# A change to a kernel

A Trainium2 kernel in Tile for eight cores. Each change is traced through the code before it is run; then its result is given, and at the end why.

## The inputs

From the reference program:

~~~python
kernel_name = 'mk_adaln_d1_jaxref_r4_17a8f1'
_drawn_inputs = setup_float32
def setup_float32(seed: int=0):
    np.random.seed(seed)
    _w = jnp.asarray
    def _L0_attn_setup():
        import jax, jax.numpy as jnp
        import numpy as np
        B, S, D_MODEL, D_K = (4, 512, 256, 1)
        D_QKV = D_MODEL * D_K
        MASK_NEG = -9000000000000000.0
        def _scaled_dot_product_attention(q, k, v):
            d_k = k.shape[-1]
            scores = jnp.einsum('bqd,bkd->bqk', q, k) / jnp.sqrt(jnp.float32(d_k))
            scores = jnp.triu(scores, k=0)
            scores = jnp.where(scores == 0, MASK_NEG, scores)
            attn = jax.nn.softmax(scores, axis=-1)
            return jnp.einsum('bqk,bkd->bqd', attn, v)
        key = jax.random.key(0)
        kx, kw = jax.random.split(key)
        x = jax.random.normal(kx, (B, S, D_MODEL), dtype=jnp.float32)
        W = jax.random.normal(kw, (D_MODEL, 3 * D_QKV), dtype=jnp.float32) * (1.0 / np.sqrt(D_MODEL))
        return {'x': x, 'W': W}
    _L0_attn_in = _L0_attn_setup()
    def _L0_ffn_setup():
        import jax, jax.numpy as jnp
        import numpy as np
        TOP_K = 2
        key = jax.random.key(0)
        k1, k2, k3, k4, k5 = jax.random.split(key, 5)
        B, S, D, F, E = (2, 256, 256, 512, 8)
        return {'x': jax.random.normal(k1, (B, S, D), dtype=jnp.float32), 'router_kernel_DE': jax.random.normal(k2, (D, E), dtype=jnp.float32) * 0.02, 'kernel_gating_EDF': jax.random.normal(k3, (E, D, F), dtype=jnp.float32) * 0.02, 'kernel_up_EDF': jax.random.normal(k4, (E, D, F), dtype=jnp.float32) * 0.02, 'kernel_down_EFD': jax.random.normal(k5, (E, F, D), dtype=jnp.float32) * 0.02}
    _L0_ffn_in = _L0_ffn_setup()
    _L0_c = _w((lambda *s: np.random.randn(*s).astype(np.float32) * 0.05)(4, 256))
    _L0_wmod = _w((lambda *s: np.random.randn(*s).astype(np.float32) * 0.05)(256, 6 * 256) * 256 ** (-0.5))
    _d = {'L0_attn_x': _L0_attn_in['x'], 'L0_attn_W': _L0_attn_in['W'], 'L0_ffn_router_kernel_DE': _L0_ffn_in['router_kernel_DE'], 'L0_ffn_kernel_gating_EDF': _L0_ffn_in['kernel_gating_EDF'], 'L0_ffn_kernel_up_EDF': _L0_ffn_in['kernel_up_EDF'], 'L0_ffn_kernel_down_EFD': _L0_ffn_in['kernel_down_EFD'], 'L0_c': _L0_c, 'L0_wmod': _L0_wmod}
    _x0 = _d['L0_attn_x']
    _d['L0_attn_x'] = jax.random.normal(jax.random.fold_in(jax.random.key(0), 1), (4, 1024, 256), dtype=_x0.dtype)
    del _x0
    return _d
def setup_float32(seed=0):
    import zlib
    import numpy as np
    out = dict(_drawn_inputs(seed))
    spreads = {}
    factors = {'L0_ffn_router_kernel_DE': 8.0,
     'L0_ffn_kernel_gating_EDF': 8.0,
     'L0_ffn_kernel_up_EDF': 8.0,
     'L0_ffn_kernel_down_EFD': 8.0}
    for name, (base, spread) in spreads.items():
        noise = np.random.default_rng([zlib.crc32(name.encode()), seed]).standard_normal(out[name].shape)
        drawn = base * np.exp(spread * noise) if base else spread * noise
        out[name] = jnp.asarray(drawn.astype(out[name].dtype))
    for name, factor in factors.items():
        out[name] = (out[name] * factor).astype(out[name].dtype)
    return out
def setup_inputs():
    return {k: jnp.asarray(v).astype(jnp.bfloat16) for k, v in setup_float32(0).items()}
~~~

## The kernel

This version passes the check below.

~~~python
import concourse.bass as bass
import concourse.tile as tile
from concourse import mybir
from concourse.masks import make_identity
BF = mybir.dt.bfloat16
F32 = mybir.dt.float32
U32 = mybir.dt.uint32
ALU = mybir.AluOpType
ACT = mybir.ActivationFunctionType
AX = mybir.AxisListType
NEG = -9.0e15
CAP = 96
def input_shard_spec():
    return {
        "L0_attn_x": (("core_a", "core_b"), None, None),
        "L0_c": (("core_a", "core_b"), None),
    }
def kernel(tc, ins, outs):
    nc = tc.nc
    x = ins["L0_attn_x"]
    W = ins["L0_attn_W"]
    R = ins["L0_ffn_router_kernel_DE"]
    Kg = ins["L0_ffn_kernel_gating_EDF"]
    Ku = ins["L0_ffn_kernel_up_EDF"]
    Kd = ins["L0_ffn_kernel_down_EFD"]
    cin = ins["L0_c"]
    Wm = ins["L0_wmod"]
    out = outs[0]
    pid = nc.partition_id()
    half = pid % 2
    ET = mybir.EngineType
    with (
        tc.sbuf_pool(name="const", bufs=1) as cp,
        tc.sbuf_pool(name="work", bufs=2) as wp,
        tc.psum_pool(name="ps", bufs=4) as pp,
        tc.psum_pool(name="ps2", bufs=2) as pp2,
    ):
        xk = cp.tile([128, 4, 2, 256], BF, name="xk")
        xv = x[0].rearrange("(t p two) d -> p t two d", p=128, two=2)
        cT = cp.tile([128, 2], BF, name="cT")
        Wmt = cp.tile([128, 2, 1536], BF, name="Wmt")
        Wmv = Wm.rearrange("(t p) f -> p t f", p=128)
        Wt = cp.tile([128, 2, 768], BF, name="Wt")
        Wv_ = W.rearrange("(t p) f -> p t f", p=128)
        nc.sync.dma_start(out=xk[:, 2:4], in_=xv[:, 2:4])
        with nc.allow_non_contiguous_dma(reason="small column load"):
            nc.scalar.dma_start(out=cT[:], in_=cin[0].rearrange("(t p) -> p t", p=128))
        nc.sync.dma_start(out=Wt[:, :, 0:512], in_=Wv_[:, :, 0:512])
        nc.sync.dma_start(out=Wmt[:, :, 0:512], in_=Wmv[:, :, 0:512])
        nc.sync.dma_start(out=xk[:, 0:2], in_=xv[:, 0:2])
        nc.sync.dma_start(out=Wmt[:, :, 512:768], in_=Wmv[:, :, 512:768])
        nc.sync.dma_start(out=Wt[:, :, 512:768], in_=Wv_[:, :, 512:768])
        nc.sync.dma_start(out=Wmt[:, :, 768:1536], in_=Wmv[:, :, 768:1536])
        Rt = cp.tile([128, 2, 8], BF, name="Rt")
        nc.sync.dma_start(out=Rt[:], in_=R.rearrange("(t p) e -> p t e", p=128))
        Kgt = cp.tile([128, 8, 2, 512], BF, name="Kgt")
        Kut = cp.tile([128, 8, 2, 512], BF, name="Kut")
        Kdt = cp.tile([128, 8, 4, 256], BF, name="Kdt")
        for e in range(8):
            nc.sync.dma_start(out=Kgt[:, e], in_=Kg[e].rearrange("(t p) f -> p t f", p=128))
            nc.sync.dma_start(out=Kut[:, e], in_=Ku[e].rearrange("(t p) f -> p t f", p=128))
            nc.sync.dma_start(out=Kdt[:, e], in_=Kd[e].rearrange("(t p) f -> p t f", p=128))
        nc.scalar.preload_act_table_set("natural_log_exp_and_others")
        wz = cp.tile([128, 512], BF, name="wz")
        nc.vector.memset(wz[:], 0.0)
        eps = cp.tile([128, 1], F32, name="eps")
        nc.vector.memset(eps[:], 1e-5)
        ident = cp.tile([128, 128], BF, name="ident")
        make_identity(nc, ident[:])
        tri = cp.tile([128, 130], BF, name="tri")
        nc.gpsimd.memset(tri[:], 0.0)
        nc.gpsimd.affine_select(
            out=tri[:], in_=tri[:], pattern=[[1, 130]], compare_op=ALU.is_ge,
            fill=NEG, base=-1, channel_multiplier=-1,
        )
        identf = cp.tile([128, 128], F32, name="identf")
        make_identity(nc, identf[:])
        cumL = cp.tile([128, 128], BF, name="cumL")
        nc.gpsimd.memset(cumL[:], 1.0)
        nc.gpsimd.affine_select(
            out=cumL[:], in_=cumL[:], pattern=[[1, 128]], compare_op=ALU.is_gt,
            fill=0.0, base=0, channel_multiplier=-1,
        )
        onesb = cp.tile([128, 128], BF, name="onesb")
        nc.gpsimd.memset(onesb[:], 1.0)
        io8 = cp.tile([128, 8], F32, name="io8")
        nc.gpsimd.iota(io8[:], pattern=[[1, 8]], base=0, channel_multiplier=0, allow_small_or_imprecise_dtypes=True)
        ioS = cp.tile([128, CAP], BF, name="ioS")
        nc.gpsimd.iota(ioS[:], pattern=[[1, CAP]], base=1, channel_multiplier=0, allow_small_or_imprecise_dtypes=True)
        nhalf = cp.tile([128, 8], F32, name="nhalf")
        nc.gpsimd.memset(nhalf[:], -0.5)
        ecst = cp.tile([128, 16], F32, name="ecst")
        nc.gpsimd.memset(ecst[:], 2.718281828459045)
        sc = cp.tile([128, 2], F32, name="sc")
        scb = cp.tile([128, 2], BF, name="scb")
        scB = cp.tile([128, 2, 128], BF, name="scB")
        modc = cp.tile([128, 8], F32, name="modc")
        SA, CA, SB, CB = 0, 2, 4, 6
        def mod_pe(gs):
            ps = pp.tile([128, 512], F32, name="modc_ps", tag="mm")
            for m, g in enumerate(gs):
                for dt in range(2):
                    for kt in range(2):
                        nc.tensor.matmul(
                            ps[:, m * 2 + dt : m * 2 + dt + 1],
                            lhsT=Wmt[:, kt, g * 256 + dt * 128 : g * 256 + dt * 128 + 128],
                            rhs=scb[:, kt : kt + 1], start=(kt == 0), stop=(kt == 1),
                        )
            return ps
        st1 = cp.tile([128, 4, 6], F32, name="st1")
        rs1 = cp.tile([128, 4, 2], F32, name="rs1")
        n1 = cp.tile([128, 4, 2, 256], BF, name="n1")
        nT = cp.tile([128, 2, 4, 256], BF, name="nT")
        def bn1(t):
            nc.vector.bn_stats(out=st1[:, t], in_=xk[:, t].rearrange("p j d -> p d j"))
        def rstd1(t0):
            sv6 = st1[:, t0 : t0 + 2].rearrange("p t (j k) -> p t j k", k=3)
            nc.scalar.activation(out=rs1[:, t0 : t0 + 2], in_=sv6[:, :, :, 2], func=ACT.Ln, bias=eps[:], scale=1.0 / 256)
            nc.scalar.activation(out=rs1[:, t0 : t0 + 2], in_=rs1[:, t0 : t0 + 2], func=ACT.Exp, scale=-0.5)
        def norm1(t, eng=None):
            for j in range(2):
                (eng or nc.vector).tensor_scalar(out=n1[:, t, j], in0=xk[:, t, j], scalar1=st1[:, t, 3 * j + 1 : 3 * j + 2],
                                        scalar2=rs1[:, t, j : j + 1], op0=ALU.subtract, op1=ALU.mult)
        def nT_pe(g):
            tps = []
            for dt in range(2):
                tp = pp.tile([128, 512], BF, name="tp", tag="mm")
                for jj in range(4):
                    nc.tensor.transpose(tp[:, jj * 128 : jj * 128 + 128],
                                        n1[:, 2 * g + jj // 2, jj % 2, dt * 128 : dt * 128 + 128], ident[:])
                tps.append(tp)
            return tps
        def nT_ev(g, tps):
            for dt in range(2):
                dst = nT[:, dt, 2 * g : 2 * g + 2].rearrange("p a b -> p (a b)")
                if dt == 0:
                    nc.scalar.copy(out=dst, in_=tps[dt][:])
                else:
                    nc.vector.tensor_copy(out=dst, in_=tps[dt][:])
        wT = cp.tile([128, 2, 2, 256], BF, name="wT")
        cas = cp.tile([128, 2], F32, name="cas")
        sab = cp.tile([128, 2], BF, name="sab")
        M1 = cp.tile([128, 2, 256], BF, name="M1")
        q0 = cp.tile([128, 2], BF, name="q0")
        g0c = cp.tile([128, 2], F32, name="g0c")
        GT = cp.tile([128, 2, 4, 128], BF, name="GT")
        mask = cp.tile([128, 256], BF, name="mask")
        def G_pe(g):
            gps = []
            for d2 in range(2):
                gp = pp.tile([128, 512], F32, name="gps", tag="mm")
                for d1 in range(2):
                    nc.tensor.matmul(gp[:, 0:256], lhsT=M1[:, d1, d2 * 128 : d2 * 128 + 128],
                                     rhs=nT[:, d1, 2 * g : 2 * g + 2, bass.ds(half * 128, 128)],
                                     start=(d1 == 0), stop=(d1 == 1))
                gps.append(gp)
            return gps
        def G_ev(g, gps):
            for d2 in range(2):
                dst = GT[:, d2, 2 * g : 2 * g + 2].rearrange("p a b -> p (a b)")
                src = gps[d2][:, 0:256]
                if d2 == 0:
                    nc.scalar.activation(out=dst, in_=src, func=ACT.Identity, scale=modc[:, CA + d2 : CA + d2 + 1],
                                         bias=g0c[:, d2 : d2 + 1])
                else:
                    nc.vector.tensor_scalar(out=dst, in0=src, scalar1=modc[:, CA + d2 : CA + d2 + 1],
                                            scalar2=g0c[:, d2 : d2 + 1], op0=ALU.mult, op1=ALU.add)
        gab = cp.tile([128, 512], F32, name="gab")
        gw = cp.tile([128, 256], F32, name="gw")
        gsv = cp.tile([128, 512], F32, name="gsv")
        gbr = cp.tile([128, 256], F32, name="gbr")
        def gate_pe(g):
            gp = pp.tile([128, 512], F32, name="gp", tag="mm")
            for kt in range(2):
                nc.tensor.matmul(gp[:, 0:256], lhsT=scB[:, kt], rhs=Wmt[:, kt, g * 256 : g * 256 + 256],
                                 start=(kt == 0), stop=(kt == 1))
            if g == 2:
                for dt in range(2):
                    nc.tensor.matmul(gp[:, 256:512], lhsT=saB[:, dt], rhs=Wt[:, dt, 512:768],
                                     start=(dt == 0), stop=(dt == 1))
                nc.scalar.copy(out=gsv[:], in_=gp[:])
                return gsv
            nc.scalar.copy(out=gbr[:], in_=gp[:, 0:256])
            return gbr
        def gate_ev(k, gp, part=None):
            dst = gab[:, k * 256 : k * 256 + 256]
            if part in (None, 0):
                nc.vector.tensor_scalar(out=gw[:], in0=gp[:, 0:256], scalar1=0.0, scalar2=-1.0e30, op0=ALU.is_lt,
                                        op1=ALU.mult)
            if part in (None, 1):
                nc.vector.scalar_tensor_tensor(out=gw[:], in0=gp[:, 0:256], scalar=0.25, in1=gw[:], op0=ALU.max, op1=ALU.add)
            if part in (None, 2):
                nc.vector.scalar_tensor_tensor(out=dst, in0=gp[:, 0:256], scalar=-0.25, in1=gw[:], op0=ALU.min, op1=ALU.max)
        Wv = cp.tile([128, 2, 256], BF, name="Wv")
        sv = cp.tile([128, 256], F32, name="sv")
        xr = cp.tile([128, 4, 256], F32, name="xr")
        saB = cp.tile([128, 2, 128], BF, name="saB")
        Rf = cp.tile([128, 2, 8], F32, name="Rf")
        Rc = cp.tile([128, 2, 8], F32, name="Rc")
        bR = cp.tile([128, 8], F32, name="bR")
        sbB = cp.tile([128, 2, 128], F32, name="sbB")
        o256 = cp.tile([128, 128], F32, name="o256")
        nc.gpsimd.memset(o256[:], 1.0 / 256.0)
        def sv_ev(sv_ps):
            nc.vector.tensor_tensor(out=sv[:], in0=sv_ps[:, 256:512], in1=gab[:, 0:256], op=ALU.mult)
            for t in (2, 3, 0, 1):
                nc.gpsimd.tensor_tensor(out=xr[:, t], in0=xk[:, t, bass.ds(half, 1), :].squeeze(1), in1=sv[:], op=ALU.add)
        def Wv_ev():
            for dt in range(2):
                nc.vector.scalar_tensor_tensor(out=Wv[:, dt], in0=Wt[:, dt, 512:768], scalar=modc[:, CA + dt : CA + dt + 1],
                                               in1=gab[:, 0:256], op0=ALU.mult, op1=ALU.mult)
        def router_pool():
            nc.gpsimd.tensor_copy(out=Rf[:], in_=Rt[:])
            nc.gpsimd.tensor_tensor(out=Rc[:], in0=Rf[:], in1=modc[:, CB : CB + 2].unsqueeze(2).to_broadcast([128, 2, 8]),
                                    op=ALU.mult)
            nc.gpsimd.tensor_copy(out=sbB[:], in_=modc[:, SB : SB + 2].unsqueeze(2).to_broadcast([128, 2, 128]))
        def router_pe():
            r_ps = pp.tile([128, 512], F32, name="r_ps", tag="mm")
            for dt in range(2):
                nc.tensor.matmul(r_ps[:, 0:8], lhsT=o256[:], rhs=Rc[:, dt], start=(dt == 0), stop=(dt == 1))
            for dt in range(2):
                nc.tensor.matmul(r_ps[:, 8:16], lhsT=sbB[:, dt], rhs=Rf[:, dt], start=(dt == 0), stop=(dt == 1))
            return r_ps
        def router_ev(r_ps):
            nc.vector.tensor_tensor(out=Rc[:], in0=Rc[:], in1=r_ps[:, 0:8].unsqueeze(1).to_broadcast([128, 2, 8]),
                                    op=ALU.subtract)
            nc.vector.tensor_copy(out=bR[:], in_=r_ps[:, 8:16])
        PT = cp.tile([128, 8, 512], BF, name="PT")
        rsum = cp.tile([128, 4], F32, name="rsum")
        x2 = cp.tile([128, 4, 256], F32, name="x2")
        UT = cp.tile([128, 2, 512], BF, name="UT")
        nTf = nT[:].rearrange("p a t k -> p a (t k)")
        def S_pe(t):
            nk = 1024 - 256 * t
            S = pp2.tile([128, 1024], F32, name="S", tag="S")
            for c0 in range(0, nk, 512):
                cw = min(512, nk - c0)
                for kt in range(2):
                    nc.tensor.matmul(S[:, c0 : c0 + cw], lhsT=GT[:, kt, t],
                                     rhs=nTf[:, kt, 256 * t + c0 : 256 * t + c0 + cw],
                                     start=(kt == 0), stop=(kt == 1 and c0 > 0))
                if c0 == 0:
                    nc.tensor.matmul(S[:, 0:256], lhsT=ident[:], rhs=mask[:], start=False, stop=True)
            return S
        def S_max(t, S):
            nk = 1024 - 256 * t
            nm = wp.tile([128, 1], F32, name="nm", bufs=4)
            nc.vector.tensor_reduce(out=nm[:], in_=S[:, 0:nk], axis=AX.X, op=ALU.max, negate=True)
            return nm
        def S_exp(t, S, nm):
            nk = 1024 - 256 * t
            P = wp.tile([128, 1024], BF, name="P")
            sm = wp.tile([128, 1], F32, name="sm", bufs=4)
            nc.scalar.activation(out=P[:, 0:nk], in_=S[:, 0:nk], func=ACT.Exp, bias=nm[:], scale=1.0, accum_out=sm[:])
            return P, sm
        def PT_pe(t, P, j0):
            nk = 1024 - 256 * t
            jn = min(4, nk // 128 - j0)
            tp = pp.tile([128, 512], BF, name="tpP", tag="mm")
            for jj in range(jn):
                nc.tensor.transpose(tp[:, jj * 128 : jj * 128 + 128], P[:, (j0 + jj) * 128 : (j0 + jj) * 128 + 128], ident[:])
            return tp, jn
        def PT_ev(t, j0, r, eng):
            tp, jn = r
            o = PT[:, 2 * t + j0 : 2 * t + j0 + jn, t * 128 : t * 128 + 128]
            i = tp[:, 0 : jn * 128].rearrange("p (a b) -> p a b", b=128)
            if eng == "v":
                nc.vector.tensor_copy(out=o, in_=i)
            else:
                nc.scalar.copy(out=o, in_=i)
        def rsum_ev(t, sm):
            nc.vector.reciprocal(rsum[:, t : t + 1], sm[:])
        def U_pe(g):
            ups = []
            js = [j for j in range(7, 4 * g + 1, -1)] + [4 * g + 1, 4 * g]
            for dt in range(2):
                up = pp.tile([128, 512], F32, name="ups", tag="mm")
                for i, j in enumerate(js):
                    w = 256 if j >= 4 * g + 2 else 128
                    nc.tensor.matmul(up[:, 0:w], lhsT=n1[:, j // 2, j % 2, dt * 128 : dt * 128 + 128],
                                     rhs=PT[:, j, 256 * g : 256 * g + w], start=(i == 0), stop=(i == len(js) - 1))
                ups.append(up)
            return ups
        def U_ev(g, ups):
            for dt in range(2):
                nc.scalar.copy(out=UT[:, dt, 256 * g : 256 * g + 256], in_=ups[dt][:, 0:256])
        def O_pe(g):
            ops = pp.tile([128, 512], F32, name="ops", tag="mm")
            for i in range(2):
                t = 2 * g + i
                for dt in range(2):
                    nc.tensor.matmul(ops[:, i * 256 : i * 256 + 256], lhsT=UT[:, dt, t * 128 : t * 128 + 128],
                                     rhs=Wv[:, dt], start=(dt == 0), stop=(dt == 1))
            return ops
        def O_ev(g, ops):
            for i in range(2):
                t = 2 * g + i
                nc.vector.scalar_tensor_tensor(out=x2[:, t], in0=ops[:, i * 256 : i * 256 + 256],
                                               scalar=rsum[:, t : t + 1], in1=xr[:, t], op0=ALU.mult, op1=ALU.add)
        st = {}
        def route(g, on_act):
            x2g = x2[:, 2 * g : 2 * g + 2]
            xT = cp.tile([128, 2, 256], F32, name=f"xT_{g}")
            tps = []
            for dt in range(2):
                tp = pp.tile([128, 512], F32, name="tp2", tag="mm")
                for i in range(2):
                    nc.tensor.transpose(tp[:, i * 128 : i * 128 + 128], x2[:, 2 * g + i, dt * 128 : dt * 128 + 128], identf[:])
                tps.append(tp)
            s6 = cp.tile([128, 6], F32, name=f"s6_{g}")
            nc.vector.bn_stats(out=s6[:], in_=x2g.rearrange("p j d -> p d j"))
            rs = cp.tile([128, 2], F32, name=f"rs_{g}")
            var = s6[:].rearrange("p (j k) -> p j k", k=3)[:, :, 2]
            if not on_act:
                nc.vector.tensor_scalar(out=rs[:], in0=var, scalar1=1.0 / 256, scalar2=1e-5, op0=ALU.mult, op1=ALU.add)
                nc.gpsimd.tensor_tensor(out=rs[:], in0=rs[:], in1=nhalf[:, 0:2], op=ALU.pow)
            nc.scalar.copy(out=xT[:, 0], in_=tps[0][:, 0:256])
            nc.vector.tensor_copy(out=xT[:, 1], in_=tps[1][:, 0:256])
            if on_act:
                nc.scalar.activation(out=rs[:], in_=var, func=ACT.Ln, bias=eps[:], scale=1.0 / 256)
                nc.scalar.activation(out=rs[:], in_=rs[:], func=ACT.Exp, scale=-0.5)
            n2b = cp.tile([128, 2, 256], BF, name=f"n2b_{g}")
            for i in range(2):
                nc.gpsimd.tensor_scalar(out=n2b[:, i], in0=x2[:, 2 * g + i], scalar1=s6[:, 3 * i + 1 : 3 * i + 2],
                                        scalar2=rs[:, i : i + 1], op0=ALU.subtract, op1=ALU.mult)
            yield 0
            lg_ps = pp.tile([128, 512], F32, name="lg_ps", tag="mm")
            for i in range(2):
                for dt in range(2):
                    nc.tensor.matmul(lg_ps[:, i * 8 : i * 8 + 8], lhsT=xT[:, dt, i * 128 : i * 128 + 128], rhs=Rc[:, dt],
                                     start=(dt == 0), stop=(dt == 1))
            lg = cp.tile([128, 2, 8], F32, name=f"lg_{g}")
            mx = cp.tile([128, 2, 8], F32, name=f"mx_{g}")
            ix = cp.tile([128, 2, 8], U32, name=f"ix_{g}")
            for i in range(2):
                nc.vector.scalar_tensor_tensor(out=lg[:, i], in0=lg_ps[:, i * 8 : i * 8 + 8], scalar=rs[:, i : i + 1],
                                               in1=bR[:], op0=ALU.mult, op1=ALU.add)
            for i in range(2):
                nc.vector.max(out=mx[:, i], in_=lg[:, i])
            dl = cp.tile([128, 2, 8], F32, name=f"dl_{g}")
            nc.vector.tensor_tensor(out=dl[:], in0=mx[:], in1=mx[:, :, 0:1].to_broadcast([128, 2, 8]), op=ALU.subtract)
            pe = cp.tile([128, 2, 8], F32, name=f"pe_{g}")
            if on_act:
                nc.scalar.activation(out=pe[:], in_=dl[:], func=ACT.Exp)
            else:
                nc.gpsimd.tensor_tensor(out=pe[:].rearrange("p a b -> p (a b)"), in0=ecst[:],
                                        in1=dl[:].rearrange("p a b -> p (a b)"), op=ALU.pow)
            for i in range(2):
                nc.vector.max_index(out=ix[:, i], in_max=mx[:, i], in_values=lg[:, i])
            oh = cp.tile([128, 2, 2, 8], BF, name=f"oh_{g}")
            nc.vector.tensor_tensor(out=oh[:], in0=io8[:].unsqueeze(1).unsqueeze(1).to_broadcast([128, 2, 2, 8]),
                                    in1=ix[:, :, 0:2].unsqueeze(3).to_broadcast([128, 2, 2, 8]), op=ALU.is_equal)
            mk = cp.tile([128, 2, 8], BF, name=f"mk_{g}")
            nc.vector.tensor_tensor(out=mk[:], in0=oh[:, :, 0], in1=oh[:, :, 1], op=ALU.add)
            def weights1():
                dp = cp.tile([128, 2], F32, name=f"dp_{g}")
                ps = cp.tile([128, 2], F32, name=f"ps_{g}")
                nc.vector.tensor_reduce(out=ps[:], in_=pe[:], axis=AX.X, op=ALU.add)
                nc.vector.reciprocal(ps[:], ps[:])
                nc.vector.tensor_tensor(out=dp[:], in0=pe[:, :, 1], in1=pe[:, :, 0], op=ALU.subtract)
                nc.vector.tensor_tensor(out=dp[:], in0=dp[:], in1=ps[:], op=ALU.mult)
                if on_act:
                    nc.scalar.activation(out=dp[:], in_=dp[:], func=ACT.Exp)
                else:
                    nc.gpsimd.tensor_tensor(out=dp[:], in0=ecst[:, 0:2], in1=dp[:], op=ALU.pow)
                return dp, ps
            if on_act:
                dp, ps = weights1()
            yield 1
            pos = pp.tile([128, 512], F32, name="pos", tag="mm")
            nc.tensor.matmul(pos[:, 0:8], lhsT=cumL[:], rhs=mk[:, 0], start=True, stop=True)
            nc.tensor.matmul(pos[:, 8:16], lhsT=onesb[:], rhs=mk[:, 0], start=True, stop=False)
            nc.tensor.matmul(pos[:, 8:16], lhsT=cumL[:], rhs=mk[:, 1], start=False, stop=True)
            selv = cp.tile([128, 2, 8, 2], BF, name=f"selv_{g}")
            nc.vector.scalar_tensor_tensor(out=selv[:].rearrange("p a b c -> p (a b) c"),
                                           in0=pos[:, 0:16].unsqueeze(2).to_broadcast([128, 16, 2]), scalar=1.0,
                                           in1=mk[:].rearrange("p a b -> p (a b)").unsqueeze(2).to_broadcast([128, 16, 2]),
                                           op0=ALU.add, op1=ALU.mult)
            sel = cp.tile([128, 2, 8, CAP], BF, name=f"sel_{g}")
            def mk_sel(eh):
                for i in range(2):
                    nc.vector.tensor_tensor(
                        out=sel[:, i, 4 * eh : 4 * eh + 4].rearrange("p e (s two) -> p e s two", two=2),
                        in0=ioS[:].rearrange("p (s two) -> p s two", two=2).unsqueeze(1).to_broadcast([128, 4, CAP // 2, 2]),
                        in1=selv[:, i, 4 * eh : 4 * eh + 4].unsqueeze(2).to_broadcast([128, 4, CAP // 2, 2]), op=ALU.is_equal)
            mk_sel(0)
            mk_sel(1)
            yield 2
            XT = cp.tile([128, 2, 8, CAP], BF, name=f"XT_{g}")
            st[g] = [XT, None, None]
            for eh in range(2):
                if eh == 1:
                    yield 2.5
                for dt in range(2):
                    xp = pp.tile([128, 512], F32, name="xp", tag="mm")
                    for i in range(2):
                        nc.tensor.matmul(xp[:, 0 : 4 * CAP], lhsT=n2b[:, i, dt * 128 : dt * 128 + 128],
                                         rhs=sel[:, i, 4 * eh : 4 * eh + 4],
                                         start=(i == 0), stop=(i == 1))
                    dst = XT[:, dt, 4 * eh : 4 * eh + 4].rearrange("p a b -> p (a b)")
                    if dt == 0:
                        nc.scalar.activation(out=dst, in_=xp[:, 0 : 4 * CAP], func=ACT.Identity,
                                             scale=modc[:, CB + dt : CB + dt + 1], bias=modc[:, SB + dt : SB + dt + 1])
                    else:
                        nc.vector.tensor_scalar(out=dst, in0=xp[:, 0 : 4 * CAP], scalar1=modc[:, CB + dt : CB + dt + 1],
                                                scalar2=modc[:, SB + dt : SB + dt + 1], op0=ALU.mult, op1=ALU.add)
            yield 3
            if not on_act:
                dp, ps = weights1()
            w12 = cp.tile([128, 2, 2], F32, name=f"w12_{g}")
            nc.vector.tensor_scalar_add(ps[:], dp[:], 1.0)
            nc.vector.reciprocal(w12[:, :, 0], ps[:])
            nc.vector.tensor_tensor(out=w12[:, :, 1], in0=w12[:, :, 0], in1=dp[:], op=ALU.mult)
            wt = cp.tile([128, 2, 8], BF, name=f"wt_{g}")
            wv = cp.tile([128, 2, 2, 8], F32, name=f"wv_{g}")
            nc.vector.tensor_tensor(out=wv[:], in0=oh[:], in1=w12[:].unsqueeze(3).to_broadcast([128, 2, 2, 8]), op=ALU.mult)
            nc.vector.tensor_tensor(out=wt[:], in0=wv[:, :, 0], in1=wv[:, :, 1], op=ALU.add)
            yield 4
            sT = cp.tile([CAP, 8, 2, 128], BF, name=f"sT_{g}")
            st[g][1] = sT
            for eq in range(2):
                tp = pp.tile([CAP, 4, 2, 128], BF, name="tpS", tag="mm")
                for e in range(4):
                    for i in range(2):
                        nc.tensor.transpose(tp[:, e, i], sel[:, i, 4 * eq + e], ident[:])
                nc.vector.tensor_copy(out=sT[:, 4 * eq : 4 * eq + 4], in_=tp[:])
                yield 5 + eq
            ws_ps = pp.tile([128, 512], F32, name="ws_ps", tag="mm")
            for e in range(8):
                for i in range(2):
                    nc.tensor.matmul(ws_ps[0:CAP, e : e + 1], lhsT=sel[:, i, e], rhs=wt[:, i, e : e + 1],
                                     start=(i == 0), stop=(i == 1))
            ws = cp.tile([CAP, 8], F32, name=f"ws_{g}")
            nc.vector.tensor_copy(out=ws[:], in_=ws_ps[0:CAP, 0:8])
            st[g][2] = ws
            yield 7
        ob = cp.tile([128, 2, 2, 256], BF, name="ob")
        accs = {}
        def up_proj(g, e):
            XT = st[g][0]
            gu = pp2.tile([128, 2, 512], F32, name="gu", tag="S")
            for m, K in ((0, Kgt), (1, Kut)):
                for f in range(4):
                    for dt in range(2):
                        nc.tensor.matmul(gu[:, m, f * CAP : f * CAP + CAP], lhsT=K[:, e, dt, f * 128 : f * 128 + 128],
                                         rhs=XT[:, dt, e], start=(dt == 0), stop=(dt == 1))
            sg = wp.tile([128, 4 * CAP], BF, name="sg", bufs=3)
            nc.scalar.activation(out=sg[:], in_=gu[:, 0, 0 : 4 * CAP], func=ACT.Silu)
            fu = wp.tile([128, 4, CAP], BF, name="fu", bufs=3)
            nc.vector.tensor_tensor(out=fu[:].rearrange("p a b -> p (a b)"), in0=sg[:], in1=gu[:, 1, 0 : 4 * CAP], op=ALU.mult)
            return fu
        def down_proj(g, e, fu):
            ws = st[g][2]
            yp = pp.tile([128, 512], F32, name="yp", tag="mm")
            for f in range(4):
                nc.tensor.matmul(yp[0:CAP, 0:256], lhsT=fu[:, f], rhs=Kdt[:, e, f], start=(f == 0), stop=(f == 3))
            ys = wp.tile([CAP, 256], BF, name="ys", bufs=3)
            if g == 1:
                nc.scalar.activation(out=ys[:], in_=yp[0:CAP, 0:256], func=ACT.Copy, scale=ws[:, e : e + 1])
                return ys
            nc.vector.scalar_tensor_tensor(out=ys[:], in0=yp[0:CAP, 0:256], scalar=ws[:, e : e + 1],
                                           in1=gab[0:CAP, 256:512], op0=ALU.mult, op1=ALU.mult)
            return ys
        def scatter(g, e, ys):
            sT = st[g][1]
            if e == 0:
                accs[g] = pp.tile([128, 512], F32, name="acc", tag="mm")
            acc = accs[g]
            for i in range(2):
                nc.tensor.matmul(acc[:, i * 256 : i * 256 + 256], lhsT=sT[:, e, i], rhs=ys[:],
                                 start=(e == 0 and i == 0), stop=(e == 7 and i == 1), skip_group_check=True)
        every = [cp.tile([128, 8, 512], BF, name=f"every{g}") for g in range(2)]
        fw = cp.tile([128, 512], F32, name="fw")
        def finish_group(g):
            src = accs[g]
            if g == 1:
                nc.vector.tensor_tensor(out=fw[:].rearrange("p (a b) -> p a b", a=2),
                                        in0=src[:].rearrange("p (a b) -> p a b", a=2),
                                        in1=gab[:, 256:512].unsqueeze(1).to_broadcast([128, 2, 256]), op=ALU.mult)
                src = fw
            nc.vector.tensor_tensor(out=ob[:, g].rearrange("p a b -> p (a b)"), in0=src[:],
                                    in1=x2[:, 2 * g : 2 * g + 2].rearrange("p a b -> p (a b)"), op=ALU.add)
        def send(g):
            with tc.collective(replica_groups=[list(range(8))], shared_outs=[every[g][:]], sems=1) as cc:
                (recv,) = cc.sems
                inc = cc.remote_dma_broadcast_einops(
                    every[g][:], ob[:, g].rearrange("p a b -> p (a b)"), remote_sem=recv, repeat="R p f -> S p R f")
                cc.wait_inc(recv, inc, acquire=[every[g][:]])
            for b in range(4):
                ov = out[b].rearrange("(t r two) d -> r two t d", r=128, two=2)
                for hh in range(2):
                    eng = nc.sync if hh == 0 or g == 1 else nc.scalar
                    eng.dma_start(out=ov[:, hh, 2 * g : 2 * g + 2],
                                  in_=every[g][:, 2 * b + hh].rearrange("p (t d) -> p t d", t=2))
        def spin(n, cols=512, dyn=False):
            spt = pp.tile([128, 512], F32, name="spin", tag="mm")
            for k in range(n):
                nc.tensor.matmul(spt[:, 0:cols], lhsT=wz[:, 0:128], rhs=wz[:, 0:cols], start=True, stop=True)
                if dyn and k == 2:
                    nc.tensor.matmul(spt[:, 0:128], lhsT=wz[:, 0:128], rhs=wz[:, bass.ds(half * 128, 128)],
                                     start=True, stop=True)
        with tc.manual_schedule(engines={ET.PE, ET.DVE, ET.Activation, ET.Pool}):
            early = cp.tile([128, 1], BF, name="early")
            nc.vector.tensor_copy(out=early[:], in_=wz[:, bass.ds(half, 1)])
            spin(6, dyn=True)
            wpss = []
            for w in range(2):
                wps = pp.tile([128, 512], BF, name="wps", tag="mm")
                for ft in range(2):
                    for dt in range(2):
                        nc.tensor.transpose(
                            wps[:, ft * 256 + dt * 128 : ft * 256 + dt * 128 + 128],
                            Wt[:, dt, w * 256 + ft * 128 : w * 256 + ft * 128 + 128], ident[:],
                        )
                wpss.append(wps)
            nc.scalar.activation(out=sc[:], in_=cT[:], func=ACT.Exp, scale=-1.0)
            bn1(3)
            nc.vector.tensor_scalar_add(sc[:], sc[:], 1.0)
            bn1(2)
            nc.vector.reciprocal(sc[:], sc[:])
            nc.vector.tensor_tensor(out=scb[:], in0=sc[:], in1=cT[:], op=ALU.mult)
            rstd1(2)
            nc.vector.tensor_copy(out=wT[:, 0].rearrange("p a b -> p (a b)"), in_=wpss[0][:])
            norm1(3)
            nc.scalar.copy(out=wT[:, 1].rearrange("p a b -> p (a b)"), in_=wpss[1][:])
            norm1(2)
            nc.gpsimd.tensor_copy(out=scB[:], in_=scb[:].unsqueeze(2).to_broadcast([128, 2, 128]))
            nc.gpsimd.tensor_copy(out=mask[:, 0:128], in_=tri[:, bass.ds(1 - half, 128)])
            nc.gpsimd.tensor_copy(out=mask[:, 128:256], in_=tri[:, 1:129])
            mps = mod_pe((0, 1))
            spin(1)
            bn1(1)
            nc.scalar.activation(out=cas[:], in_=mps[:, 2:4], func=ACT.Copy, scale=1.0 / 16.0, bias=1.0 / 16.0)
            nc.scalar.activation(out=modc[:, 2:4], in_=mps[:, 2:4], func=ACT.Copy, bias=1.0)
            nc.scalar.copy(out=sab[:], in_=mps[:, 0:2])
            M_ps = pp.tile([128, 512], F32, name="M_ps", tag="mm")
            for dt in range(2):
                for ft in range(2):
                    nc.tensor.matmul(
                        M_ps[:, dt * 256 : dt * 256 + 256],
                        lhsT=wT[:, 0, ft, dt * 128 : dt * 128 + 128], rhs=wT[:, 1, ft, :],
                        start=(ft == 0), stop=(ft == 1),
                    )
            q_ps = pp.tile([128, 512], F32, name="q_ps", tag="mm")
            for ft in range(2):
                for dt in range(2):
                    nc.tensor.matmul(q_ps[:, ft : ft + 1], lhsT=Wt[:, dt, ft * 128 : ft * 128 + 128], rhs=sab[:, dt : dt + 1],
                                     start=(dt == 0), stop=(dt == 1))
            tps = nT_pe(1)
            nc.scalar.mul(q0[:], q_ps[:, 0:2], 1.0 / 16.0)
            for dt in range(2):
                nc.scalar.activation(out=M1[:, dt], in_=M_ps[:, dt * 256 : dt * 256 + 256], func=ACT.Copy,
                                     scale=cas[:, dt : dt + 1])
            for dt in range(2):
                nc.vector.tensor_copy(out=nT[:, dt, 2:4].rearrange("p a b -> p (a b)"), in_=tps[dt][:])
            for d2 in range(2):
                for ft in range(2):
                    nc.tensor.matmul(q_ps[:, 8 + d2 : 9 + d2], lhsT=wT[:, 1, ft, d2 * 128 : d2 * 128 + 128],
                                     rhs=q0[:, ft : ft + 1], start=(ft == 0), stop=(ft == 1))
            nc.vector.tensor_tensor(out=g0c[:], in0=q_ps[:, 8:10], in1=modc[:, CA : CA + 2], op=ALU.mult)
            nc.gpsimd.tensor_copy(out=saB[:], in_=sab[:].unsqueeze(2).to_broadcast([128, 2, 128]))
            bn1(0)
            spin(1)
            gps1 = G_pe(1)
            G_ev(1, gps1)
            rstd1(0)
            gp = gate_pe(2)
            mps = mod_pe((3, 4))
            nc.scalar.activation(out=modc[:, CB : CB + 2], in_=mps[:, 2:4], func=ACT.Copy, bias=1.0)
            nc.scalar.copy(out=modc[:, SB : SB + 2], in_=mps[:, 0:2])
            S3 = S_pe(3)
            S2 = S_pe(2)
            router_pool()
            norm1(0, nc.gpsimd)
            norm1(1)
            nm3 = S_max(3, S3)
            P3, sm3 = S_exp(3, S3, nm3)
            gate_ev(0, gp, 0)
            nm2 = S_max(2, S2)
            P2, sm2 = S_exp(2, S2, nm2)
            gate_ev(0, gp, 1)
            spin(1)
            pt3 = PT_pe(3, P3, 0)
            PT_ev(3, 0, pt3, "v")
            gate_ev(0, gp, 2)
            rps = router_pe()
            sv_ev(gp)
            pt2 = PT_pe(2, P2, 0)
            router_ev(rps)
            PT_ev(2, 0, pt2, "v")
            spin(1)
            ups1 = U_pe(1)
            Wv_ev()
            tps = nT_pe(0)
            U_ev(1, ups1)
            rsum_ev(3, sm3)
            rsum_ev(2, sm2)
            ops1 = O_pe(1)
            nT_ev(0, tps)
            gps0 = G_pe(0)
            O_ev(1, ops1)
            G_ev(0, gps0)
            r1 = route(1, True)
            next(r1)
            S1 = S_pe(1)
            nm1 = S_max(1, S1)
            P1, sm1 = S_exp(1, S1, nm1)
            next(r1)
            S0 = S_pe(0)
            nm0 = S_max(0, S0)
            pa = PT_pe(1, P1, 0)
            PT_ev(1, 0, pa, "a")
            P0, sm0 = S_exp(0, S0, nm0)
            next(r1)
            spin(1)
            pb = PT_pe(1, P1, 4)
            spin(3)
            next(r1)
            PT_ev(1, 4, pb, "v")
            next(r1)
            rsum_ev(1, sm1)
            rsum_ev(0, sm0)
            next(r1)
            next(r1)
            tasks = [(g, e) for g in (1, 0) for e in range(8)]
            fus, yss = {}, {}
            r0 = route(0, False)
            hold = {}
            def side(s):
                if s == 0:
                    next(r1)
                elif s == 1:
                    p = PT_pe(0, P0, 0)
                    PT_ev(0, 0, p, "v")
                    p = PT_pe(0, P0, 4)
                    PT_ev(0, 4, p, "a")
                elif s == 2:
                    hold["u"] = U_pe(0)
                    U_ev(0, hold["u"])
                elif s == 3:
                    O_ev(0, O_pe(0))
                elif s in (4, 5):
                    next(r0)
                elif s == 6:
                    next(r0)
                    next(r0)
                elif s == 7:
                    next(r0)
                elif s == 8:
                    gate_ev(1, gate_pe(5))
                    next(r0)
                    next(r0)
                    next(r0)
            for s in range(18):
                if s < 16:
                    fus[s] = up_proj(*tasks[s])
                if s == 1:
                    next(r1)
                if s == 9:
                    next(r0)
                if 1 <= s < 17:
                    yss[s - 1] = down_proj(*tasks[s - 1], fus.pop(s - 1))
                if s >= 2:
                    scatter(*tasks[s - 2], yss.pop(s - 2))
                if s == 9:
                    finish_group(1)
                side(s)
            finish_group(0)
        send(1)
        send(0)
~~~

## The check

Each version is built for the chip and then run in the instruction-level simulator with its race detector on. The run must end, and the outputs must be finite and agree with the reference within bounds. A version can fail by a data race, a semaphore race, a deadlock, NaN or inf, wrong values, a read of memory that it has not written, or a refusal by the build. The simulator fills memory that was never written with NaN and refuses most reads of bytes that still belong to an earlier tile. Tile gives a tile its slot at its first write; tiles of one tag take their slots in the order in which the code first writes them, while other ready work may be reordered; a deadlock over slots is found when the kernel is built. The race detector takes semaphore waits and drains, with what follows from them, as order. Queue order serves between TensorE's matmuls and transposes, except in the row-tile case below; on another engine it does not order a compute instruction's write after an earlier compute instruction's read, whatever the distance. It also counts as data races, when nothing orders them, two engines on one PSUM bank and 32-partition quadrant, reads included; two matmuls from different row tiles of one tiling mode into one bank and quadrant; and two Pool instructions in which different Q7 cores both read or both write the same 16 partitions, the cores being counted from each operand's start partition. A wait on an engine's compute instruction covers its earlier compute instructions. Most reads of SBUF or PSUM bytes last written under another tensor's name are refused, padding included.

## Change 1, to the kernel above

~~~diff
--- before.py
+++ after.py
@@ -298,6 +298,9 @@
                 nc.vector.scalar_tensor_tensor(out=x2[:, t], in0=ops[:, i * 256 : i * 256 + 256],
                                                scalar=rsum[:, t : t + 1], in1=xr[:, t], op0=ALU.mult, op1=ALU.add)
         st = {}
+        full = {}
+        cmax = cp.tile([128, 2], F32, name="cmax")
+        cflag = cp.tile([128, 1], mybir.dt.int32, name="cflag")
         def route(g, on_act):
             x2g = x2[:, 2 * g : 2 * g + 2]
             xT = cp.tile([128, 2, 256], F32, name=f"xT_{g}")
@@ -367,10 +370,13 @@
             if on_act:
                 dp, ps = weights1()
             yield 1
+            wt = cp.tile([128, 2, 8], BF, name=f"wt_{g}")
             pos = pp.tile([128, 512], F32, name="pos", tag="mm")
             nc.tensor.matmul(pos[:, 0:8], lhsT=cumL[:], rhs=mk[:, 0], start=True, stop=True)
             nc.tensor.matmul(pos[:, 8:16], lhsT=onesb[:], rhs=mk[:, 0], start=True, stop=False)
             nc.tensor.matmul(pos[:, 8:16], lhsT=cumL[:], rhs=mk[:, 1], start=False, stop=True)
+            for i in range(2):
+                nc.tensor.matmul(pos[:, 16:24], lhsT=onesb[:], rhs=mk[:, i], start=(i == 0), stop=(i == 1))
             selv = cp.tile([128, 2, 8, 2], BF, name=f"selv_{g}")
             nc.vector.scalar_tensor_tensor(out=selv[:].rearrange("p a b c -> p (a b) c"),
                                            in0=pos[:, 0:16].unsqueeze(2).to_broadcast([128, 16, 2]), scalar=1.0,
@@ -385,6 +391,8 @@
                         in1=selv[:, i, 4 * eh : 4 * eh + 4].unsqueeze(2).to_broadcast([128, 4, CAP // 2, 2]), op=ALU.is_equal)
             mk_sel(0)
             mk_sel(1)
+            nc.vector.tensor_reduce(out=cmax[:, g : g + 1], in_=pos[:, 16:24], axis=AX.X, op=ALU.max)
+            full[g] = (n2b, selv, wt)
             yield 2
             XT = cp.tile([128, 2, 8, CAP], BF, name=f"XT_{g}")
             st[g] = [XT, None, None]
@@ -411,7 +419,6 @@
             nc.vector.tensor_scalar_add(ps[:], dp[:], 1.0)
             nc.vector.reciprocal(w12[:, :, 0], ps[:])
             nc.vector.tensor_tensor(out=w12[:, :, 1], in0=w12[:, :, 0], in1=dp[:], op=ALU.mult)
-            wt = cp.tile([128, 2, 8], BF, name=f"wt_{g}")
             wv = cp.tile([128, 2, 2, 8], F32, name=f"wv_{g}")
             nc.vector.tensor_tensor(out=wv[:], in0=oh[:], in1=w12[:].unsqueeze(3).to_broadcast([128, 2, 2, 8]), op=ALU.mult)
             nc.vector.tensor_tensor(out=wt[:], in0=wv[:, :, 0], in1=wv[:, :, 1], op=ALU.add)
@@ -469,6 +476,47 @@
             for i in range(2):
                 nc.tensor.matmul(acc[:, i * 256 : i * 256 + 256], lhsT=sT[:, e, i], rhs=ys[:],
                                  start=(e == 0 and i == 0), stop=(e == 7 and i == 1), skip_group_check=True)
+        def overflow():
+            nc.vector.tensor_tensor(out=cflag[:], in0=cmax[:, 0:1], in1=cmax[:, 1:2], op=ALU.max)
+            most = nc.values_load(cflag[0:1, 0:1], engines=[ET.PE, ET.DVE, ET.Activation], min_val=0, max_val=256)
+            with tc.If(most > CAP, preferred_fallthrough_block=False):
+                hT = cp.tile([128, 2, 2, 256], BF, name="hT")
+                wr = cp.tile([128, 2, 2, 8], F32, name="wr")
+                sgo = cp.tile([128, 1024], BF, name="sgo")
+                fuo = cp.tile([128, 4, 256], BF, name="fuo")
+                yo = cp.tile([128, 256], F32, name="yo")
+                for g in range(2):
+                    n2b, selv, wt = full[g]
+                    for dt in range(2):
+                        tp = pp2.tile([128, 2048], BF, name="tpo", tag="S")
+                        for i in range(2):
+                            nc.tensor.transpose(tp[:, i * 128 : i * 128 + 128], n2b[:, i, dt * 128 : dt * 128 + 128], ident[:])
+                        nc.vector.tensor_scalar(out=hT[:, dt, g], in0=tp[:, 0:256], scalar1=modc[:, CB + dt : CB + dt + 1],
+                                                scalar2=modc[:, SB + dt : SB + dt + 1], op0=ALU.mult, op1=ALU.add)
+                    nc.vector.scalar_tensor_tensor(out=wr[:, g], in0=selv[:, :, :, 0], scalar=float(CAP), in1=wt[:],
+                                                   op0=ALU.is_gt, op1=ALU.mult)
+                for g in range(2):
+                    for e in range(8):
+                        pg = []
+                        for K in (Kgt, Kut):
+                            po = pp2.tile([128, 1024], F32, name="po", tag="S")
+                            for f in range(4):
+                                for dt in range(2):
+                                    nc.tensor.matmul(po[:, f * 256 : f * 256 + 256], lhsT=K[:, e, dt, f * 128 : f * 128 + 128],
+                                                     rhs=hT[:, dt, g], start=(dt == 0), stop=(dt == 1))
+                            pg.append(po)
+                        nc.scalar.activation(out=sgo[:], in_=pg[0][:], func=ACT.Silu)
+                        nc.vector.tensor_tensor(out=fuo[:].rearrange("p a b -> p (a b)"), in0=sgo[:], in1=pg[1][:], op=ALU.mult)
+                        yp = pp2.tile([128, 1024], F32, name="ypo", tag="S")
+                        for i in range(2):
+                            for f in range(4):
+                                nc.tensor.matmul(yp[:, i * 256 : i * 256 + 256], lhsT=fuo[:, f, i * 128 : i * 128 + 128],
+                                                 rhs=Kdt[:, e, f], start=(f == 0), stop=(f == 3))
+                        for i in range(2):
+                            nc.vector.scalar_tensor_tensor(out=yo[:], in0=yp[:, i * 256 : i * 256 + 256],
+                                                           scalar=wr[:, g, i, e : e + 1], in1=gab[:, 256:512],
+                                                           op0=ALU.mult, op1=ALU.mult)
+                            nc.vector.tensor_tensor(out=x2[:, 2 * g + i], in0=x2[:, 2 * g + i], in1=yo[:], op=ALU.add)
         every = [cp.tile([128, 8, 512], BF, name=f"every{g}") for g in range(2)]
         fw = cp.tile([128, 512], F32, name="fw")
         def finish_group(g):
@@ -663,6 +711,7 @@
                 if s >= 2:
                     scatter(*tasks[s - 2], yss.pop(s - 2))
                 if s == 9:
+                    overflow()
                     finish_group(1)
                 side(s)
             finish_group(0)
~~~

### Trace

1. The hunks, in order.
 - Before `route`: dict `full`, SBUF tiles `cmax` [128,2] F32 and `cflag` [128,1] int32.
 - `route`, after `yield 1`: the `wt` tile call moves up, and two matmuls write `pos[:, 16:24]` (tag "mm", one bank).
 - After `mk_sel(1)`: a DVE reduce writes `cmax[:, g]`, and `full[g]` stores `n2b, selv, wt`.
 - The old `wt` line goes.
 - `overflow()`: a max into `cflag`, `values_load` on PE, DVE and Activation, then `tc.If` with SBUF tiles hT, wr, sgo, fuo, yo and PSUM tiles tpo, po, ypo on tag "S".
 - Loop: `overflow()` at s == 9, before `finish_group(1)`.

2. `pos[:, 16:24]`. Do the new starts damage the older groups? The Trainium skill's PSUM page says `first_mm` clears the bits of the whole 2 KiB bank, not the data. The order on PE is columns 0:8 complete; 8:16 start, then 8:16 accumulate; 16:24 start, then accumulate. When 16:24 starts, 8:16 has already received its second term, so only bits are lost. The i=1 matmul finds the bits of 16:24 set by i=0 and adds. The result is the per-expert count over 256 tokens, an exact integer in fp32, equal on every partition because `onesb` is all ones. Columns 16:24 are written before the reduce reads them.

3. Slot life of `pos`. Its last reader moves from the `selv` operation to the `cmax` reduce, with four DVE operations between them. Could a later "mm" tile wait in a circle? The reduce needs only the `pos` matmuls, and the DVE work in front of it (`selv`, `mk_sel`) needs `pos`, `mk` and `ioS`. None of those needs a later "mm" tile, so PE is at most delayed.

4. `wt`. The tile call is now in the `yield 1` segment, but the first write is still `nc.vector.tensor_tensor(out=wt[:], ...)` in the segment after `yield 3`. A slot is given at first write and the name is unique per group, so the move alone changes nothing. The generator keeps `wt` as a local, and `ws_ps` reads the same object.

5. Is everything `overflow()` reads written by s == 9? Group 1 ran through its yields before and early in the loop. For r0: s=4 reaches yield 0; s=5, yield 1; s=6, yields 2 and 2.5, with `pos`, `selv`, `cmax[:, 0:1]` and `full[0]`; s=7, yield 3; s=8, `gate_ev(1, ...)` and then yields 4, 5 and 6, with `wt` written on the way to 4; s=9, yield 7 before `down_proj`. So `cmax` has both columns, `full` has both keys, and `gab[:, 256:512]` was written at s=8. `x2[:, 0:2]` was written at s=3. No unwritten read appears.

6. Operand legality. `cflag` is a DVE max of two [128,1] F32 columns into int32; counts are at most 256. The PSUM reduce has one PSUM input and fp32 output. `wr` takes `selv[:, :, :, 0]` [128,2,8] and `wt` [128,2,8], both SBUF; the 1-based positions up to 256 are exact in BF. The transposes use BF data, `ident` and a BF output, with pairs aligned in 128-column runs. `fuo` multiplies SBUF `sgo` with PSUM `pg[1]`, a single PSUM input. No Pool instruction or DMA touches PSUM.

7. PSUM space. tpo is 2048 × 2 = 4096 bytes; po and ypo are 1024 × 4 = 4096. `S` and `gu` are already 4096, so tag "S" stays at two slots of two banks, beside four banks of "mm": eight in all. A matmul writes 256 fp32 columns: f=0,1 fall in bank 0 and f=2,3 in bank 1, so none crosses a bank, and each dt pair closes before the next start.

8. Slots inside the If. Per expert, po(Kg) and po(Ku) hold both slots. ypo needs the first: the Silu on ACT frees it, depending only on po(Kg). The next po waits on the `fuo` multiply, the next but one on the two `yo` operations. Each release comes earlier in program order than its claimant. At entry, `gu` of s=8 and s=9 already have their `sg` and `fu` reads issued. `accs[1]` holds an "mm" slot, which the block never asks for. No circle forms.

9. What if the branch is not taken: does a wait that lived inside the block go missing for `gu` at s=10? PE must load `cflag`, which DVE writes after `fu` of s=9. A wait on that write covers the earlier DVE instructions, and `fu` itself waited on `sg` from ACT. Both `gu` reads are therefore ordered before PE passes the branch, whatever happens inside. `finish_group(1)` on DVE reads the acc of `scatter` issued before the branch. How Tile carries its observed clock out of an untaken block is not printed; the block is a supported construct for which Tile generates the semaphores.

10. Values when taken. `selv` > 96 marks exactly the pairs that `sel` (iota 1 to 96) cannot match. `hT` is n2b transposed, times CB plus SB, the same as `XT`. The term y × wr × `gab[:, 256:512]` is added to `x2`, which `finish_group` reads afterwards for both groups. `route` read `x2` long before, and Tile tracks that write-after-read, the Pool reader included. Average load is 256 × 2 / 8 = 64 per expert, so the branch is probably skipped on this data; either path yields the intended sum.

11. SBUF. New bytes per partition: 2048 + 128 + 2048 + 2048 + 1024 + two small tiles, about 7.3 KB. The existing tiles come to roughly 170 KB (three 16 KB weight tiles, two 8 KB `every` tiles, about 28 KB of route tiles and the rest), far under 208 KiB.

12. Weighing. The riskiest new access is the conditional block itself: PSUM slots of tag "S" and `x2` touched on one path only. The load of `cflag` by PE, ACT and DVE closes it for the "S" slots. What remains is how the builder treats an If inside `manual_schedule`, and nothing printed speaks against it. No certain fault was met; the forecast is a pass.

Verdict before the run: it passes the check (chance of passing: 81 in 100).

### Result

The version passed the check.

## Why change 1 passed

A near version deadlocked:

~~~text
concourse.bass_interp.DeadlockException: Deadlock detected!
Tile tpo_1084 (needed by I-1078, BassTileConditionalBlock from kernel.py::482) is waiting for a slot of tag 'mm' of pool 'ps' (bufs=4); only 1 of that tag's slots is held (by acc_693), but this control-flow block can't start until as many are free as its body uses.
If the tiles on a line above must be live at the same time, raise bufs= for their tag or give some of them another tag.
Core 0, ins I-1630, InstTensorTensor from kernel.py::525 deadlocked waiting for instruction I-1078, BassTileConditionalBlock from kernel.py::482 to start in instruction I-1630
[cut]
~~~

From that version to this one:

~~~diff
--- before.py
+++ after.py
@@ -489,5 +489,5 @@
                     n2b, selv, wt = full[g]
                     for dt in range(2):
-                        tp = pp.tile([128, 512], BF, name="tpo", tag="mm")
+                        tp = pp2.tile([128, 2048], BF, name="tpo", tag="S")
                         for i in range(2):
                             nc.tensor.transpose(tp[:, i * 128 : i * 128 + 128], n2b[:, i, dt * 128 : dt * 128 + 128], ident[:])
@@ -508,5 +508,5 @@
                         nc.scalar.activation(out=sgo[:], in_=pg[0][:], func=ACT.Silu)
                         nc.vector.tensor_tensor(out=fuo[:].rearrange("p a b -> p (a b)"), in0=sgo[:], in1=pg[1][:], op=ALU.mult)
-                        yp = pp.tile([128, 512], F32, name="ypo", tag="mm")
+                        yp = pp2.tile([128, 1024], F32, name="ypo", tag="S")
                         for i in range(2):
                             for f in range(4):
~~~

The place most likely to break is the slots of the conditional block's PSUM tiles. The message gives the rule: the block "can't start until as many are free as its body uses", all at once.

At s == 9, `accs[1]` (`acc_693`) holds one of the four "mm" slots. Its last reader is `finish_group(1)`, written after `overflow()`. The near version put `tpo` and `ypo` on tag "mm", so the block needed more of that tag than the three slots left. The blocked instruction, I-1630, an InstTensorTensor waiting for I-1078 to start, is by its line (525, counted from the `tc.If` at 482) the `fw` multiply of `finish_group(1)`, the acc's last reader, which would free its slot: DVE waits for the block and the block waits for that slot.

Here the two differing lines, `tp = pp2.tile([128, 2048], BF, name="tpo", tag="S")` and `yp = pp2.tile([128, 1024], F32, name="ypo", tag="S")`, keep the body wholly on tag "S". Its two slots are last held by the `gu` tiles of s=8 and s=9, whose readers `sg` and `fu` are issued in `up_proj` before `overflow()`. Both slots can therefore be free at entry, and the acc never matters. Each tile is 4096 bytes, the size of `S` and `gu`, so the tag does not grow.

The trace in hindsight. The forecast was right. Step 8 decided it: "`accs[1]` holds an "mm" slot, which the block never asks for", with the `gu` readers issued before entry. It argued release by release inside the body and did not have the all-at-once entry rule, but its facts satisfy that rule too. Recounted and correct: 4096 bytes per tile, eight banks, the average load of 64, s=8 reaching yield 6, about 7.3 KB added.

Step 9 left open how Tile carries its clock out of an untaken block, and step 12 how the builder treats an If inside `manual_schedule`; the pass shows that the builder accepts the If here and that the path the run took has no fault in the simulator. It does not show how Tile carries its clock out of an untaken block, since which path ran is not printed, and it shows nothing for the chip. Step 10's skipped branch on this data is likely, not shown.

To carry over. When a `tc.If` block is added under Tile inside `manual_schedule`, count per tag the slots its body uses and the slots held at entry by tiles that the body does not use and whose last reader, on one of the listed engines, is written after the block; the body's need must fit in the rest.
